# Conditioned residual matmul in raw Bass: host-side grouping of x, out and weights, a four-turn ring, and credit-style semaphores with each engine's work in one loop

A Trainium2 kernel in raw Bass, reviewed for correctness before it was run.

## The reference

~~~python
import numpy as np
import jax
import jax.numpy as jnp
def _softmax(x, axis=-1):
    return jax.nn.softmax(x, axis=axis)
def _gelu(x):
    return jax.nn.gelu(x, approximate=True)
def _silu(x):
    return jax.nn.silu(x)
def _sigmoid(x):
    return jax.nn.sigmoid(x)
def _layernorm(x, axis=-1, eps=1e-05):
    m = jnp.mean(x, axis=axis, keepdims=True)
    v = jnp.var(x, axis=axis, keepdims=True)
    return (x - m) / jnp.sqrt(v + eps)
def _scatter_add(tgt, idx, src, axis=0):
    return tgt.at[idx].add(src)
def _segment_sum(src, seg, n):
    return jax.ops.segment_sum(src, seg, n)
kernel_name = 'mk_cond_resid_d1_seqx_r2_2180f5'
def setup_inputs(seed: int=0):
    np.random.seed(seed)
    _w = jnp.asarray
    def _rec_inputs():
        import jax
        import jax.numpy as jnp
        _rk = jax.random.key(seed)
        x = -7.109e-05 + 0.9999 * jax.random.normal(jax.random.fold_in(_rk, 1), (64, 128, 2048), jnp.float32)
        _lenS = 128 - jax.random.randint(jax.random.fold_in(_rk, 7), (64,), 0, max(1, 128 // 4) + 1, jnp.int32)
        _lenS2 = 128 - jax.random.randint(jax.random.fold_in(_rk, 8), (64,), 0, max(1, 128 // 4) + 1, jnp.int32)
        itok_B_0_15 = jax.random.randint(jax.random.fold_in(_rk, 11), (64,), 0, 16, jnp.int32)
        return (x, itok_B_0_15)
    x, itok_B_0_15 = _rec_inputs()
    def _L0_cond_setup():
        import jax, jax.numpy as jnp
        import numpy as np
        B, C, T = (64, 128, 2048)
        S, D = (16, 128)
        key = jax.random.key(seed)
        k1, k2, k3 = jax.random.split(key, 3)
        x = jax.random.normal(k1, (B, C, T), dtype=jnp.float32)
        condition = jax.random.randint(k2, (B,), 0, S, dtype=jnp.int64)
        bound = float(np.sqrt(6.0 / C))
        weights = jax.random.uniform(k3, (S, C, D), dtype=jnp.float32, minval=-bound, maxval=bound)
        return {'x': x, 'condition': condition, 'weights': weights}
    _L0_cond_all = _L0_cond_setup()
    _L0_cond_in = {k: v for k, v in _L0_cond_all.items() if k in ('weights',)}
    del _L0_cond_all
    return {'x': x, 'itok_B_0_15': itok_B_0_15, 'L0_cond_weights': _L0_cond_in['weights']}
def reference(x, itok_B_0_15, L0_cond_weights):
    import jax
    import jax.numpy as jnp
    def _L0_cond_ref(x, condition, weights):
        import jax, jax.numpy as jnp
        import numpy as np
        B, C, T = (64, 128, 2048)
        S, D = (16, 128)
        W = weights[condition]
        return jnp.einsum('bct,bcd->bdt', x, W)
    x = x + _L0_cond_ref(x, itok_B_0_15, L0_cond_weights)
    return x
_drawn_inputs = setup_inputs
def setup_inputs(seed=0):
    import zlib
    import numpy as np
    out = dict(_drawn_inputs(seed))
    spreads = {}
    factors = {}
    for name, (base, spread) in spreads.items():
        noise = np.random.default_rng([zlib.crc32(name.encode()), seed]).standard_normal(out[name].shape)
        drawn = base * np.exp(spread * noise) if base else spread * noise
        out[name] = jnp.asarray(drawn.astype(out[name].dtype))
    for name, factor in factors.items():
        out[name] = (out[name] * factor).astype(out[name].dtype)
    return out
~~~

## The kernel before

This version passed the check below.

~~~python
from contextlib import ExitStack
import concourse.bass as bass
from concourse import mybir
from concourse.alu_op_type import AluOpType
BANK_COLUMNS = 512
PSUM_BANKS = 8
BATCHES = 2
STEPS = 4
RING_TURNS = 2
def conditioned_residual(nc, x, condition, weights, out):
    fp32 = mybir.dt.float32
    batches, channels, time = x.shape
    states, _, features = weights.shape
    turns = batches // (STEPS * BATCHES)
    group = BATCHES * time
    matmuls = time // BANK_COLUMNS
    psum_slots = PSUM_BANKS // matmuls
    with ExitStack() as ctx:
        def sbuf(name, shape, dtype=fp32):
            return ctx.enter_context(nc.sbuf_tensor(name, shape, dtype))
        def sem(name):
            return ctx.enter_context(nc.semaphore(name))
        x_ring = sbuf("x_ring", [channels, RING_TURNS * STEPS * group])
        weight_table = sbuf("weight_table", [channels, states * features])
        chosen_weights = [sbuf(f"chosen_weights{b}", [channels, features]) for b in range(STEPS * BATCHES)]
        condition_row = sbuf("condition_row", [1, batches], condition.dtype)
        product = ctx.enter_context(nc.psum_tensor("product", [features, psum_slots, time], fp32))
        condition_loaded = sem("condition_loaded")
        table_loaded = sem("table_loaded")
        x_loaded = [sem(f"x_loaded{u}") for u in range(STEPS)]
        out_stored = [sem(f"out_stored{u}") for u in range(STEPS)]
        weights_chosen = sem("weights_chosen")
        product_done = sem("product_done")
        sum_done = sem("sum_done")
        def ring_column(turn, u):
            return (turn % RING_TURNS) * (STEPS * group) + u * group
        def batches_of(tensor, turn, u):
            first = turn * (STEPS * BATCHES) + u * BATCHES
            return tensor[bass.ds(first, BATCHES)].rearrange("b c t -> c b t")
        def ring_group(turn, u):
            return x_ring[:, bass.ds(ring_column(turn, u), group)].rearrange("c (b t) -> c b t", b=BATCHES)
        block = ctx.enter_context(nc.Block())
        @block.sync
        def _(sp):
            def load(turn, u):
                sp.dma_start(ring_group(turn, u), batches_of(x, turn, u)).then_inc(x_loaded[u], 16)
            for u in range(STEPS):
                load(0, u)
            with sp.Fori(1, RING_TURNS) as turn:
                for u in range(STEPS):
                    sp.wait_ge(x_loaded[u], 16 * turn)
                    load(turn, u)
            with sp.Fori(RING_TURNS, turns) as turn:
                for u in range(STEPS):
                    sp.wait_ge(x_loaded[u], 16 * turn)
                    sp.wait_ge(out_stored[u], 16 * (turn - RING_TURNS + 1))
                    load(turn, u)
        @block.gpsimd
        def _(pool):
            def choose(turn, b):
                state = pool.value_load(condition_row[0:1, bass.ds(turn * (STEPS * BATCHES) + b, 1)],
                                        min_val=0, max_val=states - 1)
                pool.tensor_copy(chosen_weights[b][:, :],
                                 weight_table[:, bass.ds(state * features, features)]
                                 ).then_inc(weights_chosen, 1)
            pool.wait_ge(condition_loaded, 16)
            pool.wait_ge(table_loaded, 16)
            for b in range(STEPS * BATCHES):
                choose(0, b)
            with pool.Fori(1, turns) as turn:
                for b in range(STEPS * BATCHES):
                    pool.wait_ge(product_done, (turn - 1) * (STEPS * BATCHES) + b + 1)
                    choose(turn, b)
        @block.tensor
        def _(pe):
            def multiply(turn, b):
                u, within = divmod(b, BATCHES)
                if within == 0:
                    pe.wait_ge(x_loaded[u], 16 * (turn + 1))
                pe.wait_ge(weights_chosen, turn * (STEPS * BATCHES) + b + 1)
                for m in range(matmuls):
                    last = pe.matmul(product[:, b % psum_slots, m * BANK_COLUMNS:(m + 1) * BANK_COLUMNS],
                                     chosen_weights[b][:, :],
                                     x_ring[:, bass.ds(ring_column(turn, u) + within * time + m * BANK_COLUMNS,
                                                       BANK_COLUMNS)],
                                     start=True, stop=True)
                last.then_inc(product_done, 1)
            for b in range(STEPS * BATCHES):
                if b >= psum_slots:
                    pe.wait_ge(sum_done, b - psum_slots + 1)
                multiply(0, b)
            with pe.Fori(1, turns) as turn:
                for b in range(STEPS * BATCHES):
                    pe.wait_ge(sum_done, turn * (STEPS * BATCHES) + b - psum_slots + 1)
                    multiply(turn, b)
        @block.vector
        def _(dve):
            with dve.Fori(0, turns) as turn:
                for b in range(STEPS * BATCHES):
                    u, within = divmod(b, BATCHES)
                    tile = x_ring[:, bass.ds(ring_column(turn, u) + within * time, time)]
                    dve.wait_ge(product_done, turn * (STEPS * BATCHES) + b + 1)
                    dve.tensor_tensor(tile, product[:, b % psum_slots, :], tile,
                                      AluOpType.add).then_inc(sum_done, 1)
        @block.scalar
        def _(act):
            def store(turn, u):
                act.wait_ge(sum_done, turn * (STEPS * BATCHES) + (u + 1) * BATCHES)
                act.dma_start(batches_of(out, turn, u), ring_group(turn, u)).then_inc(out_stored[u], 16)
            act.dma_start(condition_row[0:1, :], condition.rearrange("(o b) -> o b", o=1)
                          ).then_inc(condition_loaded, 16)
            act.dma_start(weight_table[:, :].rearrange("c (s d) -> c s d", s=states),
                          weights.rearrange("s c d -> c s d")).then_inc(table_loaded, 16)
            for u in range(STEPS):
                store(0, u)
            with act.Fori(1, turns) as turn:
                for u in range(STEPS):
                    act.wait_ge(out_stored[u], 16 * turn)
                    store(turn, u)
            for u in range(STEPS):
                act.wait_ge(out_stored[u], 16 * turns)
def kernel(x, itok_B_0_15, L0_cond_weights):
    import numpy as np
    import concourse.bacc as bacc
    from concourse.bass_utils import run_bass_kernel_spmd
    nc = bacc.Bacc("TRN2", target_bir_lowering=False, num_devices=1)
    arrays = {
        "x": np.ascontiguousarray(x),
        "condition": np.ascontiguousarray(itok_B_0_15),
        "weights": np.ascontiguousarray(L0_cond_weights),
    }
    args = [nc.dram_tensor(name, a.shape, mybir.dt.from_np(a.dtype), kind="ExternalInput").ap()
            for name, a in arrays.items()]
    out = nc.dram_tensor("out", arrays["x"].shape, mybir.dt.float32, kind="ExternalOutput").ap()
    conditioned_residual(nc, *args, out)
    result = run_bass_kernel_spmd(nc, [arrays], core_ids=[0])
    return result.results[0]["out"]
~~~

## The change

The host lays out x as 32 groups of two batches with 16 KiB rows and puts the weight table channel-first, so that every bulk DMA becomes a plain two-dimensional copy. On the chip the peeled first turns are folded into one loop per engine by giving semaphores starting credits, among them `room_free` for ring slots, `weights_free` for chosen weights and `psum_free` for PSUM halves. Each ring slot still holds x, is summed in place by the vector engine and is stored from the same bytes. Two groups are in flight per turn, with four turns of ring depth.

~~~diff
--- before.py
+++ after.py
@@ -3,135 +3,127 @@
 from concourse import mybir
 from concourse.alu_op_type import AluOpType
 BANK_COLUMNS = 512
 PSUM_BANKS = 8
-BATCHES = 2
-STEPS = 4
-RING_TURNS = 2
+GROUP = 2
+IN_FLIGHT = 2
+RING_TURNS = 4
 def conditioned_residual(nc, x, condition, weights, out):
     fp32 = mybir.dt.float32
-    batches, channels, time = x.shape
-    states, _, features = weights.shape
-    turns = batches // (STEPS * BATCHES)
-    group = BATCHES * time
+    groups, channels, group_columns = x.shape
+    batches = groups * GROUP
+    time = group_columns // GROUP
+    _, states, features = weights.shape
     matmuls = time // BANK_COLUMNS
     psum_slots = PSUM_BANKS // matmuls
+    per_turn = IN_FLIGHT * GROUP
+    turns = batches // per_turn
     with ExitStack() as ctx:
         def sbuf(name, shape, dtype=fp32):
             return ctx.enter_context(nc.sbuf_tensor(name, shape, dtype))
         def sem(name):
             return ctx.enter_context(nc.semaphore(name))
-        x_ring = sbuf("x_ring", [channels, RING_TURNS * STEPS * group])
+        x_ring = sbuf("x_ring", [channels, RING_TURNS * IN_FLIGHT * group_columns])
         weight_table = sbuf("weight_table", [channels, states * features])
-        chosen_weights = [sbuf(f"chosen_weights{b}", [channels, features]) for b in range(STEPS * BATCHES)]
+        chosen_weights = [sbuf(f"chosen_weights{b}", [channels, features]) for b in range(per_turn)]
         condition_row = sbuf("condition_row", [1, batches], condition.dtype)
         product = ctx.enter_context(nc.psum_tensor("product", [features, psum_slots, time], fp32))
         condition_loaded = sem("condition_loaded")
         table_loaded = sem("table_loaded")
-        x_loaded = [sem(f"x_loaded{u}") for u in range(STEPS)]
-        out_stored = [sem(f"out_stored{u}") for u in range(STEPS)]
+        x_loaded = [sem(f"x_loaded{g}") for g in range(IN_FLIGHT)]
+        room_free = [sem(f"room_free{g}") for g in range(IN_FLIGHT)]
+        weights_free = sem("weights_free")
         weights_chosen = sem("weights_chosen")
         product_done = sem("product_done")
-        sum_done = sem("sum_done")
-        def ring_column(turn, u):
-            return (turn % RING_TURNS) * (STEPS * group) + u * group
-        def batches_of(tensor, turn, u):
-            first = turn * (STEPS * BATCHES) + u * BATCHES
-            return tensor[bass.ds(first, BATCHES)].rearrange("b c t -> c b t")
-        def ring_group(turn, u):
-            return x_ring[:, bass.ds(ring_column(turn, u), group)].rearrange("c (b t) -> c b t", b=BATCHES)
+        psum_free = sem("psum_free")
+        def ring_column(turn, g):
+            return (turn % RING_TURNS) * (IN_FLIGHT * group_columns) + g * group_columns
+        def ring_group(turn, g):
+            return x_ring[:, bass.ds(ring_column(turn, g), group_columns)]
+        def dram_group(tensor, turn, g):
+            return tensor[bass.ds(turn * IN_FLIGHT + g, 1)].rearrange("o c t -> c (o t)")
         block = ctx.enter_context(nc.Block())
         @block.sync
         def _(sp):
-            def load(turn, u):
-                sp.dma_start(ring_group(turn, u), batches_of(x, turn, u)).then_inc(x_loaded[u], 16)
-            for u in range(STEPS):
-                load(0, u)
-            with sp.Fori(1, RING_TURNS) as turn:
-                for u in range(STEPS):
-                    sp.wait_ge(x_loaded[u], 16 * turn)
-                    load(turn, u)
-            with sp.Fori(RING_TURNS, turns) as turn:
-                for u in range(STEPS):
-                    sp.wait_ge(x_loaded[u], 16 * turn)
-                    sp.wait_ge(out_stored[u], 16 * (turn - RING_TURNS + 1))
-                    load(turn, u)
+            for g in range(IN_FLIGHT):
+                sp.sem_inc(x_loaded[g], 16)
+                sp.sem_inc(room_free[g], 16 * RING_TURNS)
+            with sp.Fori(0, turns) as turn:
+                for g in range(IN_FLIGHT):
+                    sp.wait_ge(x_loaded[g], 16 * (turn + 1))
+                    sp.wait_ge(room_free[g], 16 * (turn + 1))
+                    sp.dma_start(ring_group(turn, g), dram_group(x, turn, g)
+                                 ).then_inc(x_loaded[g], 16)
         @block.gpsimd
         def _(pool):
-            def choose(turn, b):
-                state = pool.value_load(condition_row[0:1, bass.ds(turn * (STEPS * BATCHES) + b, 1)],
-                                        min_val=0, max_val=states - 1)
-                pool.tensor_copy(chosen_weights[b][:, :],
-                                 weight_table[:, bass.ds(state * features, features)]
-                                 ).then_inc(weights_chosen, 1)
             pool.wait_ge(condition_loaded, 16)
             pool.wait_ge(table_loaded, 16)
-            for b in range(STEPS * BATCHES):
-                choose(0, b)
-            with pool.Fori(1, turns) as turn:
-                for b in range(STEPS * BATCHES):
-                    pool.wait_ge(product_done, (turn - 1) * (STEPS * BATCHES) + b + 1)
-                    choose(turn, b)
+            pool.sem_inc(weights_free, per_turn)
+            with pool.Fori(0, turns) as turn:
+                for b in range(per_turn):
+                    pool.wait_ge(weights_free, turn * per_turn + b + 1)
+                    state = pool.value_load(condition_row[0:1, bass.ds(turn * per_turn + b, 1)],
+                                            min_val=0, max_val=states - 1)
+                    pool.tensor_copy(chosen_weights[b][:, :],
+                                     weight_table[:, bass.ds(state * features, features)]
+                                     ).then_inc(weights_chosen, 1)
         @block.tensor
         def _(pe):
-            def multiply(turn, b):
-                u, within = divmod(b, BATCHES)
-                if within == 0:
-                    pe.wait_ge(x_loaded[u], 16 * (turn + 1))
-                pe.wait_ge(weights_chosen, turn * (STEPS * BATCHES) + b + 1)
-                for m in range(matmuls):
-                    last = pe.matmul(product[:, b % psum_slots, m * BANK_COLUMNS:(m + 1) * BANK_COLUMNS],
-                                     chosen_weights[b][:, :],
-                                     x_ring[:, bass.ds(ring_column(turn, u) + within * time + m * BANK_COLUMNS,
-                                                       BANK_COLUMNS)],
-                                     start=True, stop=True)
-                last.then_inc(product_done, 1)
-            for b in range(STEPS * BATCHES):
-                if b >= psum_slots:
-                    pe.wait_ge(sum_done, b - psum_slots + 1)
-                multiply(0, b)
-            with pe.Fori(1, turns) as turn:
-                for b in range(STEPS * BATCHES):
-                    pe.wait_ge(sum_done, turn * (STEPS * BATCHES) + b - psum_slots + 1)
-                    multiply(turn, b)
+            with pe.Fori(0, turns) as turn:
+                for b in range(per_turn):
+                    g, within = divmod(b, GROUP)
+                    if within == 0:
+                        pe.wait_ge(x_loaded[g], 16 * (turn + 2))
+                    pe.wait_ge(weights_chosen, turn * per_turn + b + 1)
+                    pe.wait_ge(psum_free, turn * per_turn + b + 1)
+                    for m in range(matmuls):
+                        last = pe.matmul(
+                            product[:, b % psum_slots, m * BANK_COLUMNS:(m + 1) * BANK_COLUMNS],
+                            chosen_weights[b][:, :],
+                            x_ring[:, bass.ds(ring_column(turn, g) + within * time + m * BANK_COLUMNS,
+                                              BANK_COLUMNS)],
+                            start=True, stop=True)
+                    last.then_inc(product_done, 1)
         @block.vector
         def _(dve):
+            dve.sem_inc(psum_free, psum_slots)
             with dve.Fori(0, turns) as turn:
-                for b in range(STEPS * BATCHES):
-                    u, within = divmod(b, BATCHES)
-                    tile = x_ring[:, bass.ds(ring_column(turn, u) + within * time, time)]
-                    dve.wait_ge(product_done, turn * (STEPS * BATCHES) + b + 1)
+                for b in range(per_turn):
+                    g, within = divmod(b, GROUP)
+                    tile = x_ring[:, bass.ds(ring_column(turn, g) + within * time, time)]
+                    dve.wait_ge(product_done, turn * per_turn + b + 1)
+                    dve.sem_inc(weights_free, 1)
                     dve.tensor_tensor(tile, product[:, b % psum_slots, :], tile,
-                                      AluOpType.add).then_inc(sum_done, 1)
+                                      AluOpType.add).then_inc(psum_free, 1)
         @block.scalar
         def _(act):
-            def store(turn, u):
-                act.wait_ge(sum_done, turn * (STEPS * BATCHES) + (u + 1) * BATCHES)
-                act.dma_start(batches_of(out, turn, u), ring_group(turn, u)).then_inc(out_stored[u], 16)
+            act.dma_start(weight_table[:, :], weights.rearrange("c s d -> c (s d)")
+                          ).then_inc(table_loaded, 16)
             act.dma_start(condition_row[0:1, :], condition.rearrange("(o b) -> o b", o=1)
                           ).then_inc(condition_loaded, 16)
-            act.dma_start(weight_table[:, :].rearrange("c (s d) -> c s d", s=states),
-                          weights.rearrange("s c d -> c s d")).then_inc(table_loaded, 16)
-            for u in range(STEPS):
-                store(0, u)
-            with act.Fori(1, turns) as turn:
-                for u in range(STEPS):
-                    act.wait_ge(out_stored[u], 16 * turn)
-                    store(turn, u)
-            for u in range(STEPS):
-                act.wait_ge(out_stored[u], 16 * turns)
+            with act.Fori(0, turns) as turn:
+                for g in range(IN_FLIGHT):
+                    act.wait_ge(room_free[g], 16 * (turn + RING_TURNS))
+                    act.wait_ge(psum_free, turn * per_turn + (g + 1) * GROUP + psum_slots)
+                    act.dma_start(dram_group(out, turn, g), ring_group(turn, g)
+                                  ).then_inc(room_free[g], 16)
+            for g in range(IN_FLIGHT):
+                act.wait_ge(room_free[g], 16 * (turns + RING_TURNS))
 def kernel(x, itok_B_0_15, L0_cond_weights):
     import numpy as np
     import concourse.bacc as bacc
     from concourse.bass_utils import run_bass_kernel_spmd
     nc = bacc.Bacc("TRN2", target_bir_lowering=False, num_devices=1)
+    batches, channels, time = x.shape
+    grouped = np.asarray(x).reshape(batches // GROUP, GROUP, channels, time).transpose(0, 2, 1, 3)
     arrays = {
-        "x": np.ascontiguousarray(x),
+        "x": np.ascontiguousarray(grouped).reshape(batches // GROUP, channels, GROUP * time),
         "condition": np.ascontiguousarray(itok_B_0_15),
-        "weights": np.ascontiguousarray(L0_cond_weights),
+        "weights": np.ascontiguousarray(np.asarray(L0_cond_weights).transpose(1, 0, 2)),
     }
     args = [nc.dram_tensor(name, a.shape, mybir.dt.from_np(a.dtype), kind="ExternalInput").ap()
             for name, a in arrays.items()]
     out = nc.dram_tensor("out", arrays["x"].shape, mybir.dt.float32, kind="ExternalOutput").ap()
     conditioned_residual(nc, *args, out)
     result = run_bass_kernel_spmd(nc, [arrays], core_ids=[0])
-    return result.results[0]["out"]
+    grouped = result.results[0]["out"].reshape(batches // GROUP, channels, GROUP, time)
+    return np.ascontiguousarray(grouped.transpose(0, 2, 1, 3)).reshape(batches, channels, time)
~~~

## The check

The check is the build for the chip, then a run in the instruction-level simulator with its race detector on. The run must end, and the outputs must be finite and agree with the reference within bounds. The ways it can end:

A. it passes
B. a data race: two accesses to the same memory (SBUF, PSUM or DRAM) that nothing orders, a PSUM bank conflict among them
C. a semaphore race: a wait that different increments can meet, or an increment or clear that is not ordered with a wait and can change what the wait sees
D. deadlock or hang: instructions wait on each other for ever, whether the build finds the cycle, the simulator stops, or the run times out
E. NaN or inf turns up in an output or on the way
F. wrong values: finite, but they differ from the reference by more than the check allows
G. a read of memory that was never written or still holds another tile's data, or an access out of bounds
H. the build refuses the kernel: no space, an operand or instruction that the hardware rules do not allow, or a check of the builder such as low-precision accumulation
I. the chip stops the program with an error

## The review, before the run

**Sizes.** x arrives as [32, 128, 4096], so `time` = 2048, `matmuls` = 4, `psum_slots` = 2, `per_turn` = 4 and `turns` = 16. SBUF per partition holds 128 KiB of ring, 8 KiB of table, 2 KiB of chosen weights and a 256 B row, which fits. `product` is 16 KiB, all eight banks, as before.

**Ring slots.** SP loads turn t after `room_free[g] >= 16*(t+1)`. The seed is 64, so turns 0 to 3 pass at once. Turn 4 needs 80, which is the seed plus store 0, the previous user of slot 0. In general load t waits for store t-4. That store followed the DVE add, which followed the PE reads, so all older accesses are ordered. The largest ring column end is 3·8192 + 4096 + 4096 = 32768, exactly the tensor.

**x_loaded.** The seed is 16, load t brings it to 16(t+2), and PE waits for `16 * (turn + 2)`. SP waits for `16 * (turn + 1)` before issuing load t, so each semaphore has one load in flight and no partial counts of two DMAs mix.

**room_free on ACT.** Store t waits for 64 + 16t, meaning the seed and every earlier store on that g. The first ACT increment therefore follows SP's seed. The final wait is 16·20 = 320 = 64 + 16·16.

**weights_free.** Pool adds 4, and DVE adds 1 after each `product_done` wait. Pool at (t, b) waits for 4t+b+1; for t ≥ 1 that is 4 plus 4(t-1)+b+1 DVE increments, so the matmuls that read `chosen_weights[b]` last turn have completed. `dve.sem_inc(weights_free, 1)` sits before the add, but it signals only the end of the PE read, which the wait just above it proves. Pool's seed precedes DVE's first increment through `weights_chosen` and `product_done`.

**psum_free.** The seed is 2, and each add gives 1 at completion. PE at batch n waits for n+1, so batch n-2, the last user of slot n%2, has been read. PE and DVE are otherwise on different groups of four banks, so no bank conflict arises. ACT waits for 4t + 2(g+1) + 2, which is both adds of that group finished.

**Other orderings.** DVE overwrites x only after `product_done` for that batch, so PE has read it. DVE's own read of the loaded x is ordered through PE's `x_loaded` wait. `condition_row` and `weight_table` are waited for in full before Pool reads either.

**Deadlock.** Every seed is issued before its first dependent wait, and none depends on a later product. SP, Pool, PE, DVE and ACT then form a chain with positive credit at each return edge.

**Layout.** Group 2t+g with `within` is batch 4t+b, matching the condition index. Weights become [c, s, d], so `state * features` selects the right [c, d] block. The output transpose on the host is the inverse of the input one. Matmul flags, fp32 accumulation and the in-place add are unchanged. No unwritten memory is read.

**Least trust.** `sp.sem_inc(x_loaded[g], 16)` and the `room_free` seed put a non-DMA increment on semaphores that DMAs also raise. The Trainium skill's "DMA: Bandwidth & Descriptors" page advises a dedicated semaphore that is 0 at first DMA use, and here they start at 16 and 64. A checker might enforce that. By ordering alone it is sound: each seed precedes the first DMA increment by program order or by ACT's wait for 64, and all thresholds are multiples of 16.

A second doubt is `rearrange("o c t -> c (o t)")`. It merges a size-1 dimension whose stride, 524288, is not 4096. No address is ambiguous with a count of one, but a strict merge check would refuse it at build.

Chances: A 77%, B 3%, C 6%, D 2%, E 1%, F 2%, G 1%, H 7%, I 1%.

Forecast: A

## The result

The version passed the check. It also gave the right result on a Trainium2 chip.

## Why

The run ended, the race detector raised nothing, the outputs agreed, and the chip gave the right result. No run with a part left out is shown. What follows is read from the code, and every slip named is not run.

**Starting credit on the load semaphore.** `sp.sem_inc(x_loaded[g], 16)` puts 16 there before any load. Load t brings the value to 16(t+2), and PE waits for `16 * (turn + 2)`. The old threshold, `16 * (turn + 1)`, would be met in turn 0 by the seed alone, so PE could read the ring before the data landed. SP waits for `16 * (turn + 1)` before issuing load t, so load t-1 has landed in full. The partial counts of two loads on one `x_loaded[g]` therefore never mix.

**Ring reuse.** The seed of `16 * RING_TURNS` is 64. Loads 0 to 3 need 16 to 64 and pass on it. Load 4 returns to the columns of load 0 and needs 80, which takes store 0 as well. ACT issues store 1 only after its own wait for 80, so store 1 cannot supply part of that count. A seed one turn larger would let load 4 overwrite columns that store 0 may still be reading.

**Store after sum.** `act.wait_ge(psum_free, turn * per_turn + (g + 1) * GROUP + psum_slots)` needs 4 for group 0 of turn 0: the seed of 2 plus two adds. Without `+ psum_slots` the seed alone would meet it, and x could leave before the sum was added. The add increments at its own completion through `.then_inc(psum_free, 1)`.

**PSUM halves.** Counting batches as n, PE waits for n+1 with a seed of 2, so batch 2 needs 3, which is the add of batch 0. Batches 0 and 2 share a half, so PE overwrites it only after DVE has finished reading it. The two halves are four separate banks each. A seed of 3 would let PE write a half that DVE had not read.

**Chosen weights.** `dve.sem_inc(weights_free, 1)` stands before the add and is tied to no add. That is enough, because it reports only that PE has finished with the weights. DVE's wait on `product_done` just above proves this, and `product_done` is raised by the last of the four matmuls. Pool at turn t, b waits for 4t+b+1. For turn 1, b=0 that is 5: the seed of 4 plus DVE's first increment. Placed above the `product_done` wait, the same increment would have let Pool overwrite weights still in use.

**Seeds against other increments.** DVE's first `weights_free` increment needs a product, which needs `weights_chosen`, which follows Pool's seed. ACT's first `room_free` increment follows its wait for 64, which only SP's seed can supply. SP's own wait for 16 on `x_loaded[g]` stands between seed and load.

**Layout.** Host grouping, the index `turn * per_turn + b` and the final transpose name the same batch. Matching outputs confirm this.

The evidence does not show which rules the builder or detector apply to seeded DMA semaphores, only that they accepted these. It gives no measure of speed.

## On a chip

The Trainium skill's PSUM page says that two engines on one bank and quadrant at the same time raise an error and corrupt data, and that an increment from a sequencer instruction does not wait for engine work still in flight; a simulator pass alone leaves the real timing of both open. By the code, `psum_free` keeps PE and DVE on different banks, and each DVE increment of `weights_free` follows a wait on the completed `product_done`. The chip result was right, though the number of chip runs is not shown.

## The review in hindsight

The forecast of A was right. The deciding steps were the sums of seeds and increments: 64 plus store 0 for load 4, 16 plus loads 0 to t for PE, and the remark that `dve.sem_inc(weights_free, 1)` "signals only the end of the PE read". The review also showed that each seed precedes the first increment by another source, which is one thing a semaphore race could have turned on.

The two doubts, DMA semaphores that start above zero and the merge of a size-1 dimension, were both accepted by the build and the run.

One step is loosely worded: "Every seed is issued before its first dependent wait." PE may reach its `psum_free` wait before DVE has issued the seed. What keeps the seeds from causing a deadlock is that no seed waits for anything its own credit must release. DVE's and SP's seeds wait for nothing, and Pool's waits only for the two table loads that ACT issues first. The review's second clause says nearly this.

## What to carry to other kernels

When peeled first trips are replaced by starting credits, recompute every threshold on that semaphore, including those of other engines that wait on it for a different purpose. For each seed, find the line that orders it before the first increment from another engine. For an increment not attached to the engine instruction, ask which event it reports and find the wait or explicit drain that proves that event is complete. Where DMAs share a semaphore and waits count them one at a time, check that each is issued only after the previous one's full count has arrived.
